# A change to a kernel

A Trainium2 kernel in raw Bass. Each change is traced through the code before it is run; then its result is given, and at the end why.

## The inputs

From the reference program:

~~~python
kernel_name = 'mk_adj_preln_d2_adj_r2_d65c6b'
~~~

The reference program's inputs, by name, type and shape:

~~~text
x: float32 [128, 120, 512]
adj: float32 [120, 120]
L0_gnn_W1: float32 [512, 128]
L0_gnn_b1: float32 [128]
L0_gnn_W2: float32 [128, 512]
L0_gnn_b2: float32 [512]
L0_gnn_g_w: float32 [128, 120]
L0_gnn_g_b: float32 [128]
L0_gnn_th_w: float32 [128, 120]
L0_gnn_th_b: float32 [128]
L0_gnn_ph_w: float32 [128, 120]
L0_gnn_ph_b: float32 [128]
L0_gnn_wo_w: float32 [120, 128]
L0_gnn_wo_b: float32 [120]
L0_gnn_bn_gamma: float32 [120]
L0_gnn_bn_beta: float32 [120]
L0_gnn_bn_mean: float32 [120]
L0_gnn_bn_var: float32 [120]
L1_gnn_bias: float32 [512]
~~~

## The kernel

This version passes the check below. Parts that the changes do not touch are left out, as marked.

~~~python
import concourse.bass as bass
from concourse import mybir
from contextlib import ExitStack
def spectral_attention_mix(
    nc, x, adj, W1, b1, W2, b2, g_w, g_b, th_w, th_b, ph_w, ph_b,
    wo_w, wo_b, bn_gamma, bn_beta, bn_mean, bn_var, l1_bias, out,
):
    F32 = mybir.dt.float32
    F32R = mybir.dt.float32r
    ALU = mybir.AluOpType
    ACT = mybir.ActivationFunctionType
    AX = mybir.AxisListType
    B, N, D = x.shape
    H = W1.shape[1]
    C = g_w.shape[0]
    M = D // 2
    KC = D // 128
    MC = M // 128
    NA = N + 1
    EPS = 1e-5
    STEPS = N - 2
    HALF = N // 2
    F = 8
    PASSES = 5
    LO, HI = -0.0113, 2.0127
    GRID = (HI - LO) / (N * F)
    LEAF = N // 8
    TOL = 8 * 2.0 ** -24 * 1.27
    SCALE = 2.0 ** 30
    ROUNDS = 7
    PER = (N - 1) // ROUNDS
    ctx = ExitStack()
    with ctx:
        def sb(name, shape, dtype=F32):
            return ctx.enter_context(nc.sbuf_tensor(name, shape, dtype))
        def sem(name):
            return ctx.enter_context(nc.semaphore(name))
        bank = [ctx.enter_context(nc.psum_tensor(f"bank{i}", [128, 512], F32)) for i in range(8)]
        ones = sb("ones", [128, 128])
        ident = sb("ident", [128, 128])
        ident15 = sb("ident15", [128, 128])
        after = sb("after", [128, 2 * N + 1])
# ... lines 43 to 47 left out
        half = sb("half", [128, 2])
        adj_s = sb("adj_s", [N, N])
        w1_s = sb("w1_s", [128, KC, H])
        w2_s = sb("w2_s", [H, D])
        b2_s = sb("b2_s", [N, D])
        b1_s = sb("b1_s", [H, 1])
        gwb = sb("gwb", [C, NA])
        phb = sb("phb", [C, NA])
        thb = sb("thb", [C, NA])
        gwT = sb("gwT", [NA, C])
        phT = sb("phT", [NA, C])
        gwT2 = [sb(f"gwT{p}", [NA, C], F32R) for p in "HL"]
        phT2 = [sb(f"phT{p}", [NA, C], F32R) for p in "HL"]
        wo_s = sb("wo_s", [N, C])
        wos = sb("wos", [N, C])
        nodes = sb("nodes", [N, 5])
        mixW = sb("mixW", [NA, N])
        U = sb("U", [N, N])
        UTI = sb("UTI", [NA, N])
        UTI2 = [sb(f"UTI{p}", [NA, N], F32R) for p in "HL"]
        VT = sb("VT", [C, N])
        x4 = sb("x4", [N, 4, D])
        xl = sb("xl", [N, 2, D])
        h2 = sb("h2", [N, 2, D])
        hT = sb("hT", [128, 2, KC * N])
        P_all = sb("P_all", [N, B * H])
        P_s = sb("P_s", [N, 2, H])
        h1T = sb("h1T", [H, N])
        x2 = sb("x2", [N, 2, D])
        x2H = sb("x2H", [NA, 4, D], F32R)
        x2L = sb("x2L", [NA, 4, D], F32R)
        phi = sb("phi", [C, M])
        g_s = sb("g_s", [C, M])
        qH = sb("qH", [NA, M], F32R)
        qL = sb("qL", [NA, M], F32R)
        VgH = sb("VgH", [128, 2, MC * N], F32R)
        VgL = sb("VgL", [128, 2, MC * N], F32R)
        p2 = sb("p2", [128, 2, KC, M])
        pTH = sb("pTH", [128, MC, D], F32R)
        pTL = sb("pTL", [128, MC, D], F32R)
        nmx = sb("nmx", [128, 2, KC])
        rsum = sb("rsum", [128, 2, KC])
        rinv = sb("rinv", [128, 2, KC])
        xp = sb("xp", [N, 4, D])
        hp = sb("hp", [NA, 2, D])
        o2 = sb("o2", [N, 2, D])
        st1 = sb("st1", [N, 2, 6])
        st2 = sb("st2", [N, 2, 6])
        mv1 = sb("mv1", [N, 2, 2])
        mv2 = sb("mv2", [N, 2, 2])
        ln1 = sb("ln1", [N, 2, 5])
        sums = sb("sums", [N, 2, 2])
        perD = sb("perD", [128, 2])
        ln2 = sb("ln2", [N, 2, 4])
        eps = sb("eps", [128, 1])
        neg1 = sb("neg1", [128, 1])
        A = sb("A", [N, N])
# ... lines 105 to 117 left out
        sc = sb("sc", [N, 40])
# ... lines 119 to 124 left out
        DD = sb("DD", [N, N, 2])
# ... lines 126 to 141 left out
        S = sb("S", [N, N])
        QT = sb("QT", [N, N])
# ... lines 144 to 146 left out
        IB = sb("IB", [N, NA])
# ... lines 148 to 171 left out
        x_loaded = [sem(f"x_loaded{i}") for i in range(4)]
# ... lines 173 to 178 left out
        h1_ready = sem("h1_ready")
        x2_done = sem("x2_done")
        x2_ready = sem("x2_ready")
        x2H_ready = sem("x2H_ready")
        x2L_ready = sem("x2L_ready")
        qL_ready = sem("qL_ready")
        pTL_ready = sem("pTL_ready")
        VgL_ready = sem("VgL_ready")
        phi_done = sem("phi_done")
        phi_pooled = sem("phi_pooled")
# ... lines 189 to 191 left out
        q_ready = sem("q_ready")
# ... lines 193 to 196 left out
        exp_done = sem("exp_done")
        inv_ready = sem("inv_ready")
        p_ready2 = sem("p_ready2")
        p_scaled = sem("p_scaled")
        pT_done = sem("pT_done")
        pT_ready = sem("pT_ready")
        r_done = sem("r_done")
        xp_ready = sem("xp_ready")
        st1_done = sem("st1_done")
        mv1_ready = sem("mv1_ready")
        nm1_ready = sem("nm1_ready")
        st2_done = sem("st2_done")
        mv2_ready = sem("mv2_ready")
        nm2_ready = sem("nm2_ready")
        hp_ready = sem("hp_ready")
        mix_done = sem("mix_done")
        out_added = sem("out_added")
        out_saved = [sem(f"out_saved{i}") for i in range(2)]
        pool_ln = sem("pool_ln")
        U4 = 4
        FIRST, LAST = 6, B + 4
        TURNS = (B - 1 - FIRST) // U4
        AFTER = FIRST + U4 * TURNS
        class Batch:
            def __init__(self, j, n):
                self.j, self.n = j, n
            def exists(self):
                return self.j is not None or 0 <= self.n < B
            def plus(self, k):
                return Batch(self.j, self.n + k)
            def count(self, times=1, more=0):
                whole = times * (self.n + 1) + more
                return whole if self.j is None else self.j * (U4 * times) + whole
            def turn(self, slots, by=16):
                whole = by * (self.n // slots + 1)
                return whole if self.j is None else self.j * (U4 // slots * by) + whole
            def of(self, a):
                return a[self.n] if self.j is None else a[bass.ds(self.j * U4 + self.n, 1)].rearrange("a n d -> (a n) d")
        def arrived(t, s):
            return (t - s) * 8 + 16
        def wait(eng, event, value):
            if not isinstance(value, int) or value > 0:
                eng.wait_ge(event, value)
        def steps(eng, body, first=0):
            for s in range(first, FIRST):
                body(Batch(None, s))
            with eng.Fori(0, TURNS) as j:
                for u in range(U4):
                    body(Batch(j, FIRST + u))
            for s in range(AFTER, LAST):
                body(Batch(None, s))
        block = ctx.enter_context(nc.Block())
        CONSTS = 18
        LOADS = 19
        HH = 20
        mark = {}
        @block.vector
        def _(dve):
            at = {"base": 0, "n": 0, "i": None, "per": 0}
            def here():
                if at["i"] is None:
                    return at["base"] + at["n"]
                return at["i"] * at["per"] + (at["base"] + at["n"])
            def step(ins):
                at["n"] += 1
                ins.then_inc(v, 1)
            def link(ins):
                step(ins)
                dve.wait_ge(v, here())
            def settle():
                dve.wait_ge(v, here())
# ... lines 268 to 274 left out
            def ttr(out_, a, b, acc, first=0.0):
                return dve.tensor_tensor_reduce(out=out_, in0=a, in1=b, scale=1.0, scalar=first,
                                                op0=ALU.mult, op1=ALU.add, accum_out=acc)
            def stt(out_, a, s_, b, op0, op1):
                return dve.scalar_tensor_tensor(out=out_, in0=a, scalar=s_, in1=b, op0=op0, op1=op1)
            def c1(k, w=1):
                return sc[:, k:k + w]
            I_N = ident[0:N, 0:N]
            AT = bank[0][0:N, 0:N]
# ... lines 284 to 314 left out
            def take_row(k, s, src):
                link(dve.tensor_tensor(ar[:, s, :], src, masks[:, s, 0, :], op=ALU.mult))
                ttr(junk[:, :], ar[:, s, :], ar[:, s, :], c1(s), 1e-30).then_inc(norm2_ready, 1)
            def take_entries(k, s):
                step(ttr(junk2[:, :], ar[:, s, :], I_N, acol[:, :]))
                step(dve.tensor_copy(c1(20), ar[:, s, bass.ds(k + 1, 1)]))
                step(dve.tensor_copy(c1(21), ident[0:N, bass.ds(k + 1, 1)]))
            def take_sign():
                step(dve.tensor_scalar(c1(2), c1(20), 0.0, 2.0, ALU.is_ge, ALU.mult))
# ... lines 324 to 394 left out
            STEP, LOW = c1(22), c1(23)
# ... lines 396 to 477 left out
            def t7(r):
                return k7[:, r, 0:7]
# ... lines 480 to 502 left out
            def choose(out_, flag, a, b):
                link(dve.tensor_tensor(c1(32), a, b, op=ALU.subtract))
                link(stt(out_, c1(32), flag, b, ALU.mult, ALU.add))
            def cut(r, k):
                return k7[:, r, k - 1:k]
# ... lines 508 to 537 left out
            step(dve.tensor_copy(VT[:, :], bank[0][0:C, 0:N]))
            step(dve.tensor_copy(UTI[:, :], bank[3][0:NA, 0:N]))
            settle()
            for whole, (high, low) in ((gwT, gwT2), (phT, phT2), (UTI, UTI2)):
                link(dve.tensor_copy(high[:, :], whole[:, :]))
                step(dve.tensor_tensor(low[:, :], whole[:, :], high[:, :], op=ALU.subtract))
            mark['weights'] = here()
            settle()
            def norm_stats(b, src, st, mv, st_done, mv_ready):
                dve.bn_stats(st[:, b.n % 2, :], src).then_inc(st_done, 1)
                dve.wait_ge(st_done, b.count())
                dve.memset(sc[:, 36:37], 0.0)
                dve.bn_aggr(mv[:, b.n % 2, :], st[:, b.n % 2, :]).then_inc(mv_ready, 1)
            def pool_pairs(b, src, dst, done, pooled, used):
                dve.wait_ge(done, b.count())
                wait(dve, used, b.count(more=-1))
                dve.tensor_reduce(dst[:, :], src[0:C, :].rearrange("p (m two) -> p m two", two=2),
                                  AX.X, ALU.max).then_inc(pooled, 1)
            def row_max(b, k):
                s = b.n % 2
                dve.wait_ge(f_done, b.count(2, k - 1))
                dve.tensor_reduce(nmx[:, s, 2 * k:2 * k + 2], bank[4 + k][:, :].rearrange("p (c m) -> p c m", c=2),
                                  AX.X, ALU.max, negate=True).then_inc(nmax_ready, 1)
            def vector_step(a):
                b, c, d, e = a.plus(-1), a.plus(-2), a.plus(-3), a.plus(-4)
                if b.exists():
                    pool_pairs(b, bank[0], phi, phi_done, phi_pooled, q_done)
                    pool_pairs(b, bank[1], g_s, g_done, g_pooled, vg_done)
                if c.exists():
                    s = c.n % 2
                    dve.wait_ge(exp_done, c.count(4))
                    dve.reciprocal(rinv[:, s, :], rsum[:, s, :]).then_inc(inv_ready, 1)
                    dve.wait_ge(inv_ready, c.count())
                    for k in range(2):
                        last = dve.tensor_scalar(p2[:, s, k, :], p2[:, s, k, :], rinv[:, s, k:k + 1], None, ALU.mult)
                    last.then_inc(p_ready2, 1)
                if d.exists():
                    dve.wait_ge(xp_ready, d.count())
                    norm_stats(d, xp[:, d.n % 4, :], st2, mv2, st2_done, mv2_ready)
                if a.exists():
                    dve.wait_ge(x2_done, a.count())
                    dve.tensor_tensor(x2[:, a.n % 2, :], bank[2][0:N, :], b2_s[:, :], op=ALU.add).then_inc(x2_ready, 1)
                if b.exists():
                    dve.wait_ge(q_ready, b.count())
                    dve.tensor_tensor(qL[:, :], bank[6][0:NA, 0:M], qH[:, :], op=ALU.subtract).then_inc(qL_ready, 1)
                    dve.wait_ge(vg_ready, b.count())
                    dve.tensor_tensor(VgL[:, b.n % 2, :], bank[0][:, 0:MC * N], VgH[:, b.n % 2, :], op=ALU.subtract).then_inc(VgL_ready, 1)
                if c.exists():
                    for m in range(MC):
                        dve.wait_ge(pT_ready, c.count(2, m - 1))
                        dve.tensor_tensor(pTL[:, m, :], bank[4 + m][:, :], pTH[:, m, :], op=ALU.subtract).then_inc(pTL_ready, 1)
                if e.exists():
                    s = e.n % 2
                    dve.wait_ge(mix_done, e.count())
                    if e.j is not None or e.n >= 2:
                        dve.wait_ge(out_saved[s], e.plus(-2).turn(2))
                    dve.tensor_tensor(o2[:, s, :], bank[7][0:N, :], xp[:, e.n % 4, :], op=ALU.add).then_inc(out_added, 1)
                if c.exists():
                    dve.wait_ge(x_loaded[c.n % 4], c.turn(4))
                    dve.wait_ge(r_done, c.count())
                    dve.tensor_tensor(xp[:, c.n % 4, :], bank[3][0:N, :], x4[:, c.n % 4, :], op=ALU.add).then_inc(xp_ready, 1)
                if b.exists():
                    row_max(b, 0)
                    row_max(b, 1)
            steps(dve, vector_step)
        @block.sync
        def _(sp):
            def load(dst, src):
                sp.dma_start(dst, src).then_inc(loaded, 16)
            def column(a):
                return a.rearrange("(n a) -> n a", a=1)
            load(adj_s[:, :], adj)
            for j, a in enumerate((wo_b, bn_gamma, bn_beta, bn_mean, bn_var)):
                load(nodes[:, j:j + 1], column(a))
            load(wo_s[:, :], wo_w)
            for dst, w, bias in ((gwb, g_w, g_b), (phb, ph_w, ph_b), (thb, th_w, th_b)):
                load(dst[:, 0:N], w)
                load(dst[:, N:NA], column(bias))
            load(w1_s[:, :, :], W1.rearrange("(k p) h -> p k h", p=128))
            load(w2_s[:, :], W2)
            load(b1_s[:, :], column(b1))
            load(b2_s[:, :], b2.partition_broadcast(N))
            for i in range(2):
                load(hp[N:NA, i, :], l1_bias.rearrange("(a n) -> a n", a=1))
            def load_x(b):
                sp.dma_start(x4[:, b.n % 4, :], b.of(x)).then_inc(x_loaded[b.n % 4], 16)
            for t in range(2):
                sp.dma_start(xl[:, t, :], x[t]).then_inc(xl_loaded[t], 16)
            with sp.Fori(2, B - 1, 2) as i:
                for s in range(2):
                    sp.wait_ge(h_ready, i + s - 1)
                    sp.dma_start(xl[:, s, :], x[bass.ds(i + s, 1)].rearrange("a n d -> (a n) d")).then_inc(xl_loaded[s], 16)
            for i in range(4):
                load_x(Batch(None, i))
            def transfer_step(a):
                c, e = a.plus(-2), a.plus(-4)
                if e.exists():
                    sp.wait_ge(out_added, e.count())
                    sp.dma_start(e.of(out), o2[:, e.n % 2, :]).then_inc(out_saved[e.n % 2], 16)
                if c.exists() and a.plus(2).exists():
                    sp.wait_ge(xp_ready, c.count())
                    load_x(a.plus(2))
            steps(sp, transfer_step)
            for i in range(2):
                sp.wait_ge(out_saved[i], 16 * (B // 2))
        @block.gpsimd
        def _(pool):
            pool.memset(ones[:, :], 1.0).then_inc(const, 1)
            pool.memset(half[:, 0:1], 0.5).then_inc(const, 1)
            pool.memset(half[:, 1:2], -0.5).then_inc(const, 1)
            pool.memset(mixW[:, :], 1.0).then_inc(const, 1)
            pool.memset(x2H[:, :, :].bitcast(F32), 1.0).then_inc(const, 1)
            pool.memset(x2L[:, :, :].bitcast(F32), 0.0).then_inc(const, 1)
# ... lines 651 to 670 left out
            for dst, first, pattern, mult in ((jcol, 0, [[0, 1]], 1), (grid, 1, [[1, F]], F), (fvec, 1, [[1, F]], 0)):
                pool.iota(dst[:, :], pattern=pattern, base=first, channel_multiplier=mult,
                          allow_small_or_imprecise_dtypes=True).then_inc(const, 1)
            def power(dst, src, e, n, counted):
                pool.wait_ge(pow_in, n)
                pool.tensor_tensor(out=dst, in0=src, in1=half[0:N, e:e + 1], op=ALU.pow).then_inc(counted, 1)
            pool.wait_ge(const, CONSTS)
            power(sc[:, 14:15], sc[:, 13:14], 1, 1, powed)
            power(sc[:, 9:10], sc[:, 8:9], 1, 2, powed)
            def factors(s, n, mv, ln, nm_ready, nth):
                pool.tensor_tensor(out=ln[:, s, 3:4], in0=mv[:, s, 0:1], in1=neg1[0:N, :], op=ALU.mult)
                pool.tensor_tensor(out=ln[:, s, 0:1], in0=mv[:, s, 1:2], in1=eps[0:N, :], op=ALU.add).then_inc(nm_ready, 1)
                pool.wait_ge(nm_ready, nth(1))
                pool.tensor_tensor(out=ln[:, s, 1:2], in0=ln[:, s, 0:1], in1=half[0:N, 1:2], op=ALU.pow).then_inc(nm_ready, 1)
                pool.wait_ge(nm_ready, nth(2))
                pool.tensor_tensor(out=ln[:, s, 2:3], in0=ln[:, s, 3:4], in1=ln[:, s, 1:2], op=ALU.mult).then_inc(nm_ready, 1)
            def root(t, s):
                pool.wait_ge(norm2_ready, t + 1)
                pool.tensor_tensor(out=sc[:, 5:6], in0=sc[:, s:s + 1], in1=half[0:N, 0:1], op=ALU.pow).then_inc(norm_ready, 1)
            def mean(t, s):
                pool.wait_ge(sum_ready, t + 1)
                pool.tensor_tensor(out=ln1[:, s, 3:4], in0=sums[:, s, 0:1], in1=perD[0:N, 1:2], op=ALU.mult).then_inc(mean_ready, 1)
            def batch_factors(t, s):
                pool.wait_ge(ssq_ready, t + 1)
                pool.tensor_tensor(out=ln1[:, s, 0:1], in0=sums[:, s, 1:2], in1=perD[0:N, 0:1], op=ALU.mult).then_inc(nm1_ready, 1)
                pool.wait_ge(nm1_ready, t * 4 + 1)
                pool.tensor_tensor(out=ln1[:, s, 4:5], in0=ln1[:, s, 0:1], in1=eps[0:N, :], op=ALU.add).then_inc(nm1_ready, 1)
                pool.wait_ge(nm1_ready, t * 4 + 2)
                pool.tensor_tensor(out=ln1[:, s, 1:2], in0=ln1[:, s, 4:5], in1=half[0:N, 1:2], op=ALU.pow).then_inc(nm1_ready, 1)
                pool.wait_ge(nm1_ready, t * 4 + 3)
                pool.tensor_tensor(out=ln1[:, s, 2:3], in0=ln1[:, s, 3:4], in1=ln1[:, s, 1:2], op=ALU.mult).then_inc(nm1_ready, 1)
# ... lines 702 to 715 left out
            batch_factors(B - 1, 1)
            power(sc[:, 19:20], sc[:, 18:19], 1, 3, powed)
            def factors_step(a):
                d = a.plus(-3)
                if d.exists():
                    pool.wait_ge(mv2_ready, d.count())
                    factors(d.n % 2, d, mv2, ln2, nm2_ready, lambda k: d.count(3, k - 3))
                if a.exists():
                    pool.wait_ge(x2H_ready, a.count())
                    pool.tensor_tensor(out=x2L[0:N, a.n % 4, :], in0=x2[:, a.n % 2, :], in1=x2H[0:N, a.n % 4, :],
                                       op=ALU.subtract).then_inc(x2L_ready, 1)
            steps(pool, factors_step)
        @block.scalar
        def _(act):
            act.preload_act_table(ACT.Exp)
            act.wait_ge(const, CONSTS)
            def select_row(k, s):
                act.activation(onehot[:, s, :], ident[0:N, bass.ds(k, 1)].broadcast_to([N, N]), ACT.Copy).then_inc(hot_ready, 1)
            def select_entries(k, s):
                act.activation(masks[:, s, 0, :], after[0:N, bass.ds(N - k, N)], ACT.Copy)
                act.activation(masks[:, s, 1, :], spike[0:N, bass.ds(N - k, N)], ACT.Copy).then_inc(masks_ready, 1)
            def sum_batch(t, s):
                act.wait_ge(xl_loaded[s], arrived(t, s))
                act.activation(h2[:, s, :], xl[:, s, :], ACT.Copy, accum_out=sums[:, s, 0:1]).then_inc(sum_ready, 1)
# ... lines 740 to 743 left out
            def keep_product(t, s):
                act.wait_ge(P_done, t + 1)
                act.activation(P_all[:, bass.ds(t * H, H)], bank[5][0:N, 0:H], ACT.Copy).then_inc(P_kept, 1)
            def keep_transpose(t, s):
                act.wait_ge(hT_done, t + 1)
                act.activation(hT[:, s, :], bank[4][:, 0:KC * N], ACT.Copy).then_inc(hT_ready, 1)
            def normalise(t, s):
                act.wait_ge(nm1_ready, t * 4 + 4)
                act.activation(h2[:, s, :], xl[:, s, :], ACT.Relu, bias=ln1[:, s, 2:3], scale=ln1[:, s, 1:2]).then_inc(h_ready, 1)
# ... lines 753 to 784 left out
            keep_product(B - 2, 0)
            keep_product(B - 1, 1)
            act.wait_ge(loaded, 16 * LOADS)
            def normalised(b, dst, src, ln, nm_ready, ready):
                s = b.n % 2
                act.wait_ge(nm_ready, b.count(3))
                act.activation(dst, src, ACT.Relu, bias=ln[:, s, 2:3], scale=ln[:, s, 1:2]).then_inc(ready, 1)
            def take_product(a):
                if a.exists():
                    wait(act, h1_done, a.count(more=-2))
                    at = a.n * H if a.j is None else a.j * (U4 * H) + a.n * H
                    act.activation(P_s[:, a.n % 2, :], P_all[:, bass.ds(at, H)], ACT.Copy).then_inc(P_ready, 1)
            act.wait_ge(P_kept, B)
            take_product(Batch(None, 0))
            def exponential(b, k):
                s = b.n % 2
                if k % 2 == 0:
                    act.wait_ge(nmax_ready, b.count(2, k // 2 - 1))
                act.activation(p2[:, s, k, :], bank[4 + k // 2][:, k % 2 * M:(k % 2 + 1) * M], ACT.Exp,
                               bias=nmx[:, s, k:k + 1], accum_out=rsum[:, s, k:k + 1]).then_inc(exp_done, 1)
            def scalar_step(a):
                b, c, d, n = a.plus(-1), a.plus(-2), a.plus(-3), a.plus(1)
                if a.exists():
                    act.wait_ge(h1_done, a.count())
                    wait(act, x2_done, a.count(more=-1))
                    act.activation(h1T[:, :], bank[2][0:H, 0:N], ACT.Relu, bias=b1_s[:, :]).then_inc(h1_ready, 1)
                if c.exists():
                    exponential(c, KC - 1)
                take_product(n)
                if c.exists():
                    act.wait_ge(inv_ready, c.count())
                    for k in range(2, KC):
                        s = c.n % 2
                        last = act.activation(p2[:, s, k, :], p2[:, s, k, :], ACT.Copy, scale=rinv[:, s, k:k + 1])
                    last.then_inc(p_scaled, 1)
                if b.exists():
                    act.wait_ge(q_done, b.count())
                    wait(act, f_done, b.count(2, -2))
                    act.activation(qH[:, :], bank[6][0:NA, 0:M], ACT.Copy).then_inc(q_ready, 1)
                    act.wait_ge(vg_done, b.count())
                    act.activation(VgH[:, b.n % 2, :], bank[0][:, 0:MC * N], ACT.Copy).then_inc(vg_ready, 1)
                if c.exists():
                    for m in range(MC):
                        act.wait_ge(pT_done, c.count(2, m - 1))
                        wait(act, r_done, c.count(more=-1))
                        act.activation(pTH[:, m, :], bank[4 + m][:, :], ACT.Copy).then_inc(pT_ready, 1)
                if a.exists():
                    act.wait_ge(x2_ready, a.count())
                    act.activation(x2H[0:N, a.n % 4, :], x2[:, a.n % 2, :], ACT.Copy).then_inc(x2H_ready, 1)
                if d.exists():
                    wait(act, mix_done, d.count(more=-2))
                    normalised(d, hp[0:N, d.n % 2, :], xp[:, d.n % 4, :], ln2, nm2_ready, hp_ready)
                if b.exists():
                    for k in range(KC - 1):
                        exponential(b, k)
            steps(act, scalar_step)
        @block.tensor
        def _(te):
            def mm(dst, lhsT, rhs):
                return te.matmul(dst, lhsT, rhs, start=True, stop=True)
            def mm3(dst, left, right, stop=True):
                (lH, lL), (rH, rL) = left, right
                te.matmul(dst, lH, rH, start=True, stop=False)
                te.matmul(dst, lH, rL, start=False, stop=False)
                return te.matmul(dst, lL, rH, start=False, stop=stop)
# ... lines 850 to 863 left out
            def rotate(k, s, first=False):
                if not first:
                    te.wait_ge(Q_ready, k)
                mm(bank[1][0:N, 0:N], ucol[:, s:s + 1].broadcast_to([N, N]), QT[:, :]).then_inc(qu_done, 1)
# ... lines 868 to 874 left out
            def transpose(t, s):
                te.wait_ge(h_ready, t + 1)
                if not (isinstance(t, int) and t == 0):
                    te.wait_ge(hT_ready, t)
                for k in range(KC):
                    last = te.transpose(bank[4][:, k * N:(k + 1) * N], h2[:, s, k * 128:(k + 1) * 128], ident[0:N, 0:N])
                last.then_inc(hT_done, 1)
# ... lines 882 to 911 left out
            te.wait_ge(v, mark['u0'])
            mm(bank[0][0:N, 0:N], U0[:, :], U0[:, :]).then_inc(pe, 1)
            te.wait_ge(v, mark['ns'])
            mm(bank[1][0:N, 0:N], UT0[:, :], NSw[:, :])
            mm(bank[2][0:N, 0:N], NSw[:, :], UT0[:, :]).then_inc(pe, 1)
            te.wait_ge(v, mark['u'])
            mm(bank[3][0:NA, 0:N], IB[:, :], UTI[0:N, :])
            mm(bank[0][0:C, 0:N], wos[:, :], UTI[0:N, :]).then_inc(pe, 1)
            te.wait_ge(v, mark['weights'])
            def tensor_step(a):
                b, c, e = a.plus(-1), a.plus(-2), a.plus(-4)
                if b.exists():
                    wait(te, VgL_ready, c.count())
                    te.wait_ge(x2L_ready, b.count())
                    x2_b = (x2H[:, b.n % 4, :], x2L[:, b.n % 4, :])
                    mm3(bank[0][0:C, :], [w[:, :] for w in phT2], x2_b).then_inc(phi_done, 1)
                    mm3(bank[1][0:C, :], [w[:, :] for w in gwT2], x2_b).then_inc(g_done, 1)
                if a.exists():
                    te.wait_ge(P_ready, a.count())
                    mm(bank[2][0:H, 0:N], P_s[:, a.n % 2, :], U[:, :]).then_inc(h1_done, 1)
                if c.exists():
                    wait(te, xp_ready, c.count(more=-1))
                    mm3(bank[3][0:N, :], [w[:, :] for w in UTI2], (x2H[:, c.n % 4, :], x2L[:, c.n % 4, :]), stop=False)
                if b.exists():
                    te.wait_ge(phi_pooled, b.count())
                    mm(bank[6][0:NA, 0:M], thb[:, :], phi[:, :]).then_inc(q_done, 1)
                if a.exists():
                    te.wait_ge(h1_ready, a.count())
                    mm(bank[2][0:N, :], h1T[:, :], w2_s[:, :]).then_inc(x2_done, 1)
                if b.exists():
                    te.wait_ge(g_pooled, b.count())
                    for m in range(MC):
                        last = mm(bank[0][:, m * N:(m + 1) * N], g_s[:, m * 128:(m + 1) * 128], VT[:, :])
                    last.then_inc(vg_done, 1)
                if c.exists():
                    te.wait_ge(p_ready2, c.count())
                    te.wait_ge(p_scaled, c.count())
                    for m in range(MC):
                        for k in range(KC):
                            last = te.transpose(bank[4 + m][:, k * 128:(k + 1) * 128],
                                                p2[:, c.n % 2, k, m * 128:(m + 1) * 128], ident[:, :])
                        last.then_inc(pT_done, 1)
                if e.exists():
                    te.wait_ge(hp_ready, e.count())
                    wait(te, out_added, e.count(more=-1))
                    mm(bank[7][0:N, :], mixW[:, :], hp[:, e.n % 2, :]).then_inc(mix_done, 1)
                if c.exists():
                    for m in range(MC):
                        at = slice(m * N, (m + 1) * N)
                        te.wait_ge(pT_ready, c.count(2, m - 1))
                        te.matmul(bank[3][0:N, :], VgH[:, c.n % 2, at], pTH[:, m, :], start=False, stop=False)
                        te.matmul(bank[3][0:N, :], VgL[:, c.n % 2, at], pTH[:, m, :], start=False, stop=False)
                    for m in range(MC):
                        at = slice(m * N, (m + 1) * N)
                        te.wait_ge(pTL_ready, c.count(2, m - 1))
                        last = te.matmul(bank[3][0:N, :], VgH[:, c.n % 2, at], pTL[:, m, :], start=False, stop=m == MC - 1)
                    last.then_inc(r_done, 1)
                if b.exists():
                    te.wait_ge(qL_ready, b.count())
                    for l in range(KC):
                        at = slice(l * 128, (l + 1) * 128)
                        last = mm3(bank[4 + l // 2][:, l % 2 * M:(l % 2 + 1) * M],
                                   (x2H[:, b.n % 4, at], x2L[:, b.n % 4, at]), (qH[:, :], qL[:, :]))
                        if l % 2:
                            last.then_inc(f_done, 1)
            steps(te, tensor_step)
_INS = ['x', 'adj', 'L0_gnn_W1', 'L0_gnn_b1', 'L0_gnn_W2', 'L0_gnn_b2', 'L0_gnn_g_w', 'L0_gnn_g_b', 'L0_gnn_th_w',
        'L0_gnn_th_b', 'L0_gnn_ph_w', 'L0_gnn_ph_b', 'L0_gnn_wo_w', 'L0_gnn_wo_b', 'L0_gnn_bn_gamma',
        'L0_gnn_bn_beta', 'L0_gnn_bn_mean', 'L0_gnn_bn_var', 'L1_gnn_bias']
_OUTS = [((128, 120, 512), 'float32')]
def kernel(**inputs):
# ... lines 983 to 988 left out
    for name in _INS:
        a = _np.ascontiguousarray(inputs[name])
        arrays[f"in_{name}_dram"] = a
        args.append(nc.dram_tensor(f"in_{name}_dram", a.shape, _mybir.dt.from_np(a.dtype), kind="ExternalInput").ap())
    for i, (shape, dtype) in enumerate(_OUTS):
        dt = _mybir.dt.from_np(_np.dtype(dtype))
        args.append(nc.dram_tensor(f"out_{i}_dram", shape, dt, kind="ExternalOutput").ap())
# ... lines 996 to 999 left out
~~~

## The check

Each version is built for the chip and then run in the instruction-level simulator with its race detector on. The run must end, and the outputs must be finite and agree with the reference within bounds. A version can fail by a data race, a semaphore race, a deadlock, NaN or inf, wrong values, a read of memory that it has not written, or a refusal by the build. The simulator fills memory that was never written with NaN and refuses most reads of bytes that still belong to an earlier tile. The race detector takes semaphore waits and drains, with what follows from them, as order. Queue order serves between TensorE's matmuls and transposes, except in the row-tile case below; on another engine it does not order a compute instruction's write after an earlier compute instruction's read, whatever the distance. It also counts as data races, when nothing orders them, two engines on one PSUM bank and 32-partition quadrant, reads included; two matmuls from different row tiles of one tiling mode into one bank and quadrant; and two Pool instructions in which different Q7 cores both read or both write the same 16 partitions, the cores being counted from each operand's start partition. A wait on an engine's compute instruction covers its earlier compute instructions. Most reads of SBUF or PSUM bytes last written under another tensor's name are refused, padding included.

## Change 1, to the kernel above

~~~diff
--- before.py
+++ after.py
@@ -49,6 +49,7 @@
         adj_s = sb("adj_s", [N, N])
         w1_s = sb("w1_s", [128, KC, H])
         w2_s = sb("w2_s", [H, D])
+        w22 = [sb(f"w2{p}", [H, D], F32R) for p in "HL"]
         b2_s = sb("b2_s", [N, D])
         b1_s = sb("b1_s", [H, 1])
         gwb = sb("gwb", [C, NA])
@@ -62,6 +63,7 @@
         wos = sb("wos", [N, C])
         nodes = sb("nodes", [N, 5])
         mixW = sb("mixW", [NA, N])
+        mixW2 = [sb(f"mixW{p}", [NA, N], F32R) for p in "HL"]
         U = sb("U", [N, N])
         UTI = sb("UTI", [NA, N])
         UTI2 = [sb(f"UTI{p}", [NA, N], F32R) for p in "HL"]
@@ -73,7 +75,8 @@
         P_all = sb("P_all", [N, B * H])
         P_s = sb("P_s", [N, 2, H])
         h1T = sb("h1T", [H, N])
-        x2 = sb("x2", [N, 2, D])
+        h1T2 = [sb(f"h1T{p}", [H, N], F32R) for p in "HL"]
+        x2 = h2
         x2H = sb("x2H", [NA, 4, D], F32R)
         x2L = sb("x2L", [NA, 4, D], F32R)
         phi = sb("phi", [C, M])
@@ -90,15 +93,13 @@
         rinv = sb("rinv", [128, 2, KC])
         xp = sb("xp", [N, 4, D])
         hp = sb("hp", [NA, 2, D])
-        o2 = sb("o2", [N, 2, D])
-        st1 = sb("st1", [N, 2, 6])
-        st2 = sb("st2", [N, 2, 6])
-        mv1 = sb("mv1", [N, 2, 2])
-        mv2 = sb("mv2", [N, 2, 2])
+        hpH = sb("hpH", [NA, 2, D], F32R)
+        hpL = sb("hpL", [NA, 2, D], F32R)
+        o2 = xl
         ln1 = sb("ln1", [N, 2, 5])
         sums = sb("sums", [N, 2, 2])
         perD = sb("perD", [128, 2])
-        ln2 = sb("ln2", [N, 2, 4])
+        ln2 = sb("ln2", [N, 2, 5])
         eps = sb("eps", [128, 1])
         neg1 = sb("neg1", [128, 1])
         A = sb("A", [N, N])
@@ -182,6 +183,10 @@
         x2H_ready = sem("x2H_ready")
         x2L_ready = sem("x2L_ready")
         qL_ready = sem("qL_ready")
+        h1H_ready = sem("h1H_ready")
+        h1L_ready = sem("h1L_ready")
+        hpH_ready = sem("hpH_ready")
+        hpL_ready = sem("hpL_ready")
         pTL_ready = sem("pTL_ready")
         VgL_ready = sem("VgL_ready")
         phi_done = sem("phi_done")
@@ -202,19 +207,17 @@
         pT_ready = sem("pT_ready")
         r_done = sem("r_done")
         xp_ready = sem("xp_ready")
-        st1_done = sem("st1_done")
-        mv1_ready = sem("mv1_ready")
         nm1_ready = sem("nm1_ready")
-        st2_done = sem("st2_done")
-        mv2_ready = sem("mv2_ready")
         nm2_ready = sem("nm2_ready")
+        mean2_ready = sem("mean2_ready")
+        ssq2_ready = sem("ssq2_ready")
         hp_ready = sem("hp_ready")
         mix_done = sem("mix_done")
         out_added = sem("out_added")
         out_saved = [sem(f"out_saved{i}") for i in range(2)]
         pool_ln = sem("pool_ln")
         U4 = 4
-        FIRST, LAST = 6, B + 4
+        FIRST, LAST = 8, B + 6
         TURNS = (B - 1 - FIRST) // U4
         AFTER = FIRST + U4 * TURNS
         class Batch:
@@ -538,16 +541,11 @@
             step(dve.tensor_copy(VT[:, :], bank[0][0:C, 0:N]))
             step(dve.tensor_copy(UTI[:, :], bank[3][0:NA, 0:N]))
             settle()
-            for whole, (high, low) in ((gwT, gwT2), (phT, phT2), (UTI, UTI2)):
+            for whole, (high, low) in ((gwT, gwT2), (phT, phT2), (UTI, UTI2), (w2_s, w22), (mixW, mixW2)):
                 link(dve.tensor_copy(high[:, :], whole[:, :]))
                 step(dve.tensor_tensor(low[:, :], whole[:, :], high[:, :], op=ALU.subtract))
             mark['weights'] = here()
             settle()
-            def norm_stats(b, src, st, mv, st_done, mv_ready):
-                dve.bn_stats(st[:, b.n % 2, :], src).then_inc(st_done, 1)
-                dve.wait_ge(st_done, b.count())
-                dve.memset(sc[:, 36:37], 0.0)
-                dve.bn_aggr(mv[:, b.n % 2, :], st[:, b.n % 2, :]).then_inc(mv_ready, 1)
             def pool_pairs(b, src, dst, done, pooled, used):
                 dve.wait_ge(done, b.count())
                 wait(dve, used, b.count(more=-1))
@@ -558,44 +556,50 @@
                 dve.wait_ge(f_done, b.count(2, k - 1))
                 dve.tensor_reduce(nmx[:, s, 2 * k:2 * k + 2], bank[4 + k][:, :].rearrange("p (c m) -> p c m", c=2),
                                   AX.X, ALU.max, negate=True).then_inc(nmax_ready, 1)
+            def keep_low_transpose(d, m):
+                dve.wait_ge(pT_ready, d.count(2, m - 1))
+                dve.tensor_tensor(pTL[:, m, :], bank[6 + m][:, :], pTH[:, m, :], op=ALU.subtract).then_inc(pTL_ready, 1)
             def vector_step(a):
-                b, c, d, e = a.plus(-1), a.plus(-2), a.plus(-3), a.plus(-4)
+                b, c, d, g = a.plus(-1), a.plus(-2), a.plus(-3), a.plus(-6)
                 if b.exists():
                     pool_pairs(b, bank[0], phi, phi_done, phi_pooled, q_done)
+                if d.exists():
+                    keep_low_transpose(d, 0)
+                if b.exists():
                     pool_pairs(b, bank[1], g_s, g_done, g_pooled, vg_done)
+                if d.exists():
+                    keep_low_transpose(d, 1)
+                if a.exists():
+                    dve.wait_ge(h1H_ready, a.count())
+                    dve.tensor_tensor(h1T2[1][:, :], h1T[:, :], h1T2[0][:, :], op=ALU.subtract).then_inc(h1L_ready, 1)
+                if b.exists():
+                    dve.wait_ge(q_ready, b.count())
+                    dve.tensor_tensor(qL[:, :], bank[6][0:NA, 0:M], qH[:, :], op=ALU.subtract).then_inc(qL_ready, 1)
                 if c.exists():
                     s = c.n % 2
                     dve.wait_ge(exp_done, c.count(4))
                     dve.reciprocal(rinv[:, s, :], rsum[:, s, :]).then_inc(inv_ready, 1)
                     dve.wait_ge(inv_ready, c.count())
-                    for k in range(2):
+                    for k in range(KC):
                         last = dve.tensor_scalar(p2[:, s, k, :], p2[:, s, k, :], rinv[:, s, k:k + 1], None, ALU.mult)
                     last.then_inc(p_ready2, 1)
-                if d.exists():
-                    dve.wait_ge(xp_ready, d.count())
-                    norm_stats(d, xp[:, d.n % 4, :], st2, mv2, st2_done, mv2_ready)
                 if a.exists():
                     dve.wait_ge(x2_done, a.count())
                     dve.tensor_tensor(x2[:, a.n % 2, :], bank[2][0:N, :], b2_s[:, :], op=ALU.add).then_inc(x2_ready, 1)
+                if d.exists():
+                    dve.wait_ge(x_loaded[d.n % 4], d.turn(4))
+                    dve.wait_ge(r_done, d.count())
+                    dve.scalar_tensor_tensor(out=xp[:, d.n % 4, :], in0=bank[3][0:N, :], scalar=1.0, in1=x4[:, d.n % 4, :],
+                                             op0=ALU.mult, op1=ALU.add, accum_out=sums[:, d.n % 2, 0:1]).then_inc(xp_ready, 1)
+                if g.exists():
+                    s = g.n % 2
+                    dve.wait_ge(mix_done, g.count())
+                    if g.j is not None or g.n >= 2:
+                        dve.wait_ge(out_saved[s], g.plus(-2).turn(2))
+                    dve.tensor_tensor(o2[:, s, :], bank[7][0:N, :], xp[:, g.n % 4, :], op=ALU.add).then_inc(out_added, 1)
                 if b.exists():
-                    dve.wait_ge(q_ready, b.count())
-                    dve.tensor_tensor(qL[:, :], bank[6][0:NA, 0:M], qH[:, :], op=ALU.subtract).then_inc(qL_ready, 1)
                     dve.wait_ge(vg_ready, b.count())
                     dve.tensor_tensor(VgL[:, b.n % 2, :], bank[0][:, 0:MC * N], VgH[:, b.n % 2, :], op=ALU.subtract).then_inc(VgL_ready, 1)
-                if c.exists():
-                    for m in range(MC):
-                        dve.wait_ge(pT_ready, c.count(2, m - 1))
-                        dve.tensor_tensor(pTL[:, m, :], bank[4 + m][:, :], pTH[:, m, :], op=ALU.subtract).then_inc(pTL_ready, 1)
-                if e.exists():
-                    s = e.n % 2
-                    dve.wait_ge(mix_done, e.count())
-                    if e.j is not None or e.n >= 2:
-                        dve.wait_ge(out_saved[s], e.plus(-2).turn(2))
-                    dve.tensor_tensor(o2[:, s, :], bank[7][0:N, :], xp[:, e.n % 4, :], op=ALU.add).then_inc(out_added, 1)
-                if c.exists():
-                    dve.wait_ge(x_loaded[c.n % 4], c.turn(4))
-                    dve.wait_ge(r_done, c.count())
-                    dve.tensor_tensor(xp[:, c.n % 4, :], bank[3][0:N, :], x4[:, c.n % 4, :], op=ALU.add).then_inc(xp_ready, 1)
                 if b.exists():
                     row_max(b, 0)
                     row_max(b, 1)
@@ -630,13 +634,13 @@
             for i in range(4):
                 load_x(Batch(None, i))
             def transfer_step(a):
-                c, e = a.plus(-2), a.plus(-4)
-                if e.exists():
-                    sp.wait_ge(out_added, e.count())
-                    sp.dma_start(e.of(out), o2[:, e.n % 2, :]).then_inc(out_saved[e.n % 2], 16)
-                if c.exists() and a.plus(2).exists():
-                    sp.wait_ge(xp_ready, c.count())
-                    load_x(a.plus(2))
+                d, g = a.plus(-3), a.plus(-6)
+                if g.exists():
+                    sp.wait_ge(out_added, g.count())
+                    sp.dma_start(g.of(out), o2[:, g.n % 2, :]).then_inc(out_saved[g.n % 2], 16)
+                if d.exists() and a.plus(1).exists():
+                    sp.wait_ge(xp_ready, d.count())
+                    load_x(a.plus(1))
             steps(sp, transfer_step)
             for i in range(2):
                 sp.wait_ge(out_saved[i], 16 * (B // 2))
@@ -677,13 +681,6 @@
             pool.wait_ge(const, CONSTS)
             power(sc[:, 14:15], sc[:, 13:14], 1, 1, powed)
             power(sc[:, 9:10], sc[:, 8:9], 1, 2, powed)
-            def factors(s, n, mv, ln, nm_ready, nth):
-                pool.tensor_tensor(out=ln[:, s, 3:4], in0=mv[:, s, 0:1], in1=neg1[0:N, :], op=ALU.mult)
-                pool.tensor_tensor(out=ln[:, s, 0:1], in0=mv[:, s, 1:2], in1=eps[0:N, :], op=ALU.add).then_inc(nm_ready, 1)
-                pool.wait_ge(nm_ready, nth(1))
-                pool.tensor_tensor(out=ln[:, s, 1:2], in0=ln[:, s, 0:1], in1=half[0:N, 1:2], op=ALU.pow).then_inc(nm_ready, 1)
-                pool.wait_ge(nm_ready, nth(2))
-                pool.tensor_tensor(out=ln[:, s, 2:3], in0=ln[:, s, 3:4], in1=ln[:, s, 1:2], op=ALU.mult).then_inc(nm_ready, 1)
             def root(t, s):
                 pool.wait_ge(norm2_ready, t + 1)
                 pool.tensor_tensor(out=sc[:, 5:6], in0=sc[:, s:s + 1], in1=half[0:N, 0:1], op=ALU.pow).then_inc(norm_ready, 1)
@@ -716,14 +713,28 @@
             batch_factors(B - 1, 1)
             power(sc[:, 19:20], sc[:, 18:19], 1, 3, powed)
             def factors_step(a):
-                d = a.plus(-3)
-                if d.exists():
-                    pool.wait_ge(mv2_ready, d.count())
-                    factors(d.n % 2, d, mv2, ln2, nm2_ready, lambda k: d.count(3, k - 3))
+                e, f = a.plus(-4), a.plus(-5)
+                if e.exists():
+                    s = e.n % 2
+                    pool.wait_ge(xp_ready, e.count())
+                    pool.tensor_tensor(out=ln2[:, s, 3:4], in0=sums[:, s, 0:1], in1=perD[0:N, 1:2], op=ALU.mult).then_inc(mean2_ready, 1)
+                if f.exists():
+                    pool.wait_ge(hpH_ready, f.count())
+                    pool.tensor_tensor(out=hpL[:, f.n % 2, :], in0=hp[:, f.n % 2, :], in1=hpH[:, f.n % 2, :],
+                                       op=ALU.subtract).then_inc(hpL_ready, 1)
                 if a.exists():
                     pool.wait_ge(x2H_ready, a.count())
                     pool.tensor_tensor(out=x2L[0:N, a.n % 4, :], in0=x2[:, a.n % 2, :], in1=x2H[0:N, a.n % 4, :],
                                        op=ALU.subtract).then_inc(x2L_ready, 1)
+                if e.exists():
+                    pool.wait_ge(ssq2_ready, e.count())
+                    pool.tensor_tensor(out=ln2[:, s, 0:1], in0=sums[:, s, 1:2], in1=perD[0:N, 0:1], op=ALU.mult).then_inc(nm2_ready, 1)
+                    pool.wait_ge(nm2_ready, e.count(4, -3))
+                    pool.tensor_tensor(out=ln2[:, s, 4:5], in0=ln2[:, s, 0:1], in1=eps[0:N, :], op=ALU.add).then_inc(nm2_ready, 1)
+                    pool.wait_ge(nm2_ready, e.count(4, -2))
+                    pool.tensor_tensor(out=ln2[:, s, 1:2], in0=ln2[:, s, 4:5], in1=half[0:N, 1:2], op=ALU.pow).then_inc(nm2_ready, 1)
+                    pool.wait_ge(nm2_ready, e.count(4, -1))
+                    pool.tensor_tensor(out=ln2[:, s, 2:3], in0=ln2[:, s, 3:4], in1=ln2[:, s, 1:2], op=ALU.mult).then_inc(nm2_ready, 1)
             steps(pool, factors_step)
         @block.scalar
         def _(act):
@@ -785,10 +796,6 @@
             keep_product(B - 2, 0)
             keep_product(B - 1, 1)
             act.wait_ge(loaded, 16 * LOADS)
-            def normalised(b, dst, src, ln, nm_ready, ready):
-                s = b.n % 2
-                act.wait_ge(nm_ready, b.count(3))
-                act.activation(dst, src, ACT.Relu, bias=ln[:, s, 2:3], scale=ln[:, s, 1:2]).then_inc(ready, 1)
             def take_product(a):
                 if a.exists():
                     wait(act, h1_done, a.count(more=-2))
@@ -803,39 +810,43 @@
                 act.activation(p2[:, s, k, :], bank[4 + k // 2][:, k % 2 * M:(k % 2 + 1) * M], ACT.Exp,
                                bias=nmx[:, s, k:k + 1], accum_out=rsum[:, s, k:k + 1]).then_inc(exp_done, 1)
             def scalar_step(a):
-                b, c, d, n = a.plus(-1), a.plus(-2), a.plus(-3), a.plus(1)
+                b, c, e, f, n = a.plus(-1), a.plus(-2), a.plus(-4), a.plus(-5), a.plus(1)
                 if a.exists():
                     act.wait_ge(h1_done, a.count())
                     wait(act, x2_done, a.count(more=-1))
                     act.activation(h1T[:, :], bank[2][0:H, 0:N], ACT.Relu, bias=b1_s[:, :]).then_inc(h1_ready, 1)
-                if c.exists():
-                    exponential(c, KC - 1)
-                take_product(n)
-                if c.exists():
-                    act.wait_ge(inv_ready, c.count())
-                    for k in range(2, KC):
-                        s = c.n % 2
-                        last = act.activation(p2[:, s, k, :], p2[:, s, k, :], ACT.Copy, scale=rinv[:, s, k:k + 1])
-                    last.then_inc(p_scaled, 1)
+                    act.wait_ge(h1_ready, a.count())
+                    act.activation(h1T2[0][:, :], h1T[:, :], ACT.Copy).then_inc(h1H_ready, 1)
                 if b.exists():
                     act.wait_ge(q_done, b.count())
                     wait(act, f_done, b.count(2, -2))
                     act.activation(qH[:, :], bank[6][0:NA, 0:M], ACT.Copy).then_inc(q_ready, 1)
+                if f.exists():
+                    s = f.n % 2
+                    wait(act, mix_done, f.count(more=-2))
+                    act.wait_ge(nm2_ready, f.count(4))
+                    act.activation(hp[0:N, s, :], xp[:, f.n % 4, :], ACT.Relu, bias=ln2[:, s, 2:3],
+                                   scale=ln2[:, s, 1:2]).then_inc(hp_ready, 1)
+                    act.wait_ge(hp_ready, f.count())
+                    act.activation(hpH[:, s, :], hp[:, s, :], ACT.Copy).then_inc(hpH_ready, 1)
+                take_product(n)
+                if e.exists():
+                    act.wait_ge(mean2_ready, e.count())
+                    act.activation(hp[0:N, e.n % 2, :], xp[:, e.n % 4, :], ACT.Square, bias=ln2[:, e.n % 2, 3:4],
+                                   accum_out=sums[:, e.n % 2, 1:2]).then_inc(ssq2_ready, 1)
+                if a.exists():
+                    act.wait_ge(x2_ready, a.count())
+                    act.activation(x2H[0:N, a.n % 4, :], x2[:, a.n % 2, :], ACT.Copy).then_inc(x2H_ready, 1)
+                if b.exists():
                     act.wait_ge(vg_done, b.count())
                     act.activation(VgH[:, b.n % 2, :], bank[0][:, 0:MC * N], ACT.Copy).then_inc(vg_ready, 1)
                 if c.exists():
                     for m in range(MC):
                         act.wait_ge(pT_done, c.count(2, m - 1))
                         wait(act, r_done, c.count(more=-1))
-                        act.activation(pTH[:, m, :], bank[4 + m][:, :], ACT.Copy).then_inc(pT_ready, 1)
-                if a.exists():
-                    act.wait_ge(x2_ready, a.count())
-                    act.activation(x2H[0:N, a.n % 4, :], x2[:, a.n % 2, :], ACT.Copy).then_inc(x2H_ready, 1)
-                if d.exists():
-                    wait(act, mix_done, d.count(more=-2))
-                    normalised(d, hp[0:N, d.n % 2, :], xp[:, d.n % 4, :], ln2, nm2_ready, hp_ready)
+                        act.activation(pTH[:, m, :], bank[6 + m][:, :], ACT.Copy).then_inc(pT_ready, 1)
                 if b.exists():
-                    for k in range(KC - 1):
+                    for k in range(KC):
                         exponential(b, k)
             steps(act, scalar_step)
         @block.tensor
@@ -919,7 +930,7 @@
             mm(bank[0][0:C, 0:N], wos[:, :], UTI[0:N, :]).then_inc(pe, 1)
             te.wait_ge(v, mark['weights'])
             def tensor_step(a):
-                b, c, e = a.plus(-1), a.plus(-2), a.plus(-4)
+                b, c, d, g = a.plus(-1), a.plus(-2), a.plus(-3), a.plus(-6)
                 if b.exists():
                     wait(te, VgL_ready, c.count())
                     te.wait_ge(x2L_ready, b.count())
@@ -929,51 +940,56 @@
                 if a.exists():
                     te.wait_ge(P_ready, a.count())
                     mm(bank[2][0:H, 0:N], P_s[:, a.n % 2, :], U[:, :]).then_inc(h1_done, 1)
-                if c.exists():
-                    wait(te, xp_ready, c.count(more=-1))
-                    mm3(bank[3][0:N, :], [w[:, :] for w in UTI2], (x2H[:, c.n % 4, :], x2L[:, c.n % 4, :]), stop=False)
+                if d.exists():
+                    wait(te, xp_ready, d.count(more=-1))
+                    mm3(bank[3][0:N, :], [w[:, :] for w in UTI2], (x2H[:, d.n % 4, :], x2L[:, d.n % 4, :]), stop=False)
                 if b.exists():
                     te.wait_ge(phi_pooled, b.count())
+                    wait(te, pTL_ready, d.count(2, -1))
                     mm(bank[6][0:NA, 0:M], thb[:, :], phi[:, :]).then_inc(q_done, 1)
+                if d.exists():
+                    te.wait_ge(pT_ready, d.count(2))
+                    for m in range(MC):
+                        at = slice(m * N, (m + 1) * N)
+                        te.matmul(bank[3][0:N, :], VgH[:, d.n % 2, at], pTH[:, m, :], start=False, stop=False)
+                        te.matmul(bank[3][0:N, :], VgL[:, d.n % 2, at], pTH[:, m, :], start=False, stop=False)
+                    for m in range(MC):
+                        at = slice(m * N, (m + 1) * N)
+                        te.wait_ge(pTL_ready, d.count(2, m - 1))
+                        last = te.matmul(bank[3][0:N, :], VgH[:, d.n % 2, at], pTL[:, m, :], start=False, stop=m == MC - 1)
+                    last.then_inc(r_done, 1)
                 if a.exists():
-                    te.wait_ge(h1_ready, a.count())
-                    mm(bank[2][0:N, :], h1T[:, :], w2_s[:, :]).then_inc(x2_done, 1)
+                    te.wait_ge(h1L_ready, a.count())
+                    mm3(bank[2][0:N, :], [h[:, :] for h in h1T2], [w[:, :] for w in w22]).then_inc(x2_done, 1)
+                if g.exists():
+                    te.wait_ge(hpL_ready, g.count())
+                    if d.exists():
+                        wait(te, pTL_ready, d.count(2))
+                    else:
+                        wait(te, out_added, g.count(more=-1))
+                    mm3(bank[7][0:N, :], [w[:, :] for w in mixW2], (hpH[:, g.n % 2, :], hpL[:, g.n % 2, :])).then_inc(mix_done, 1)
                 if b.exists():
                     te.wait_ge(g_pooled, b.count())
                     for m in range(MC):
                         last = mm(bank[0][:, m * N:(m + 1) * N], g_s[:, m * 128:(m + 1) * 128], VT[:, :])
                     last.then_inc(vg_done, 1)
-                if c.exists():
-                    te.wait_ge(p_ready2, c.count())
-                    te.wait_ge(p_scaled, c.count())
-                    for m in range(MC):
-                        for k in range(KC):
-                            last = te.transpose(bank[4 + m][:, k * 128:(k + 1) * 128],
-                                                p2[:, c.n % 2, k, m * 128:(m + 1) * 128], ident[:, :])
-                        last.then_inc(pT_done, 1)
-                if e.exists():
-                    te.wait_ge(hp_ready, e.count())
-                    wait(te, out_added, e.count(more=-1))
-                    mm(bank[7][0:N, :], mixW[:, :], hp[:, e.n % 2, :]).then_inc(mix_done, 1)
-                if c.exists():
-                    for m in range(MC):
-                        at = slice(m * N, (m + 1) * N)
-                        te.wait_ge(pT_ready, c.count(2, m - 1))
-                        te.matmul(bank[3][0:N, :], VgH[:, c.n % 2, at], pTH[:, m, :], start=False, stop=False)
-                        te.matmul(bank[3][0:N, :], VgL[:, c.n % 2, at], pTH[:, m, :], start=False, stop=False)
-                    for m in range(MC):
-                        at = slice(m * N, (m + 1) * N)
-                        te.wait_ge(pTL_ready, c.count(2, m - 1))
-                        last = te.matmul(bank[3][0:N, :], VgH[:, c.n % 2, at], pTL[:, m, :], start=False, stop=m == MC - 1)
-                    last.then_inc(r_done, 1)
-                if b.exists():
                     te.wait_ge(qL_ready, b.count())
+                    wait(te, exp_done, c.count(4))
                     for l in range(KC):
                         at = slice(l * 128, (l + 1) * 128)
                         last = mm3(bank[4 + l // 2][:, l % 2 * M:(l % 2 + 1) * M],
                                    (x2H[:, b.n % 4, at], x2L[:, b.n % 4, at]), (qH[:, :], qL[:, :]))
                         if l % 2:
                             last.then_inc(f_done, 1)
+                if c.exists():
+                    te.wait_ge(p_ready2, c.count())
+                    for m in range(MC):
+                        if m == 1 and g.exists():
+                            te.wait_ge(out_added, g.count())
+                        for k in range(KC):
+                            last = te.transpose(bank[6 + m][:, k * 128:(k + 1) * 128],
+                                                p2[:, c.n % 2, k, m * 128:(m + 1) * 128], ident[:, :])
+                        last.then_inc(pT_done, 1)
             steps(te, tensor_step)
 _INS = ['x', 'adj', 'L0_gnn_W1', 'L0_gnn_b1', 'L0_gnn_W2', 'L0_gnn_b2', 'L0_gnn_g_w', 'L0_gnn_g_b', 'L0_gnn_th_w',
         'L0_gnn_th_b', 'L0_gnn_ph_w', 'L0_gnn_ph_b', 'L0_gnn_wo_w', 'L0_gnn_wo_b', 'L0_gnn_bn_gamma',
~~~

### Trace

1. Hunks in order.
 - Allocations: adds `w22`, `mixW2`, `h1T2`, `hpH`, `hpL`. `x2 = h2` and `o2 = xl` become aliases. `st1`, `st2`, `mv1`, `mv2` go, and `ln2` grows to 5 columns.
 - Semaphores: adds `h1H_ready`, `h1L_ready`, `hpH_ready`, `hpL_ready`, `mean2_ready`, `ssq2_ready`; four go. `FIRST, LAST = 8, B + 6`.
 - Vector: splits of `w2_s` and `mixW`; low transposes and xp move to d (−3), output to g (−6); all four p2 chunks are scaled here; xp takes `accum_out`.
 - Sync: store for g, load for a+1.
 - Pool: mean and variance for e (−4), `hpL` for f (−5).
 - Scalar: `h1T2[0]`, Square for e, hp/hpH for f, four exponentials for b, pTH from banks 6 and 7.
 - Tensor: split products, transposes into banks 6 and 7 at the end of the step, product r for d.

2. Loop bounds. The output shape gives B=128, N=120, D=512, so KC=4, MC=2. TURNS=(127-8)//4=29 and AFTER=124. In the loop a runs 8..123: g starts at 2, and a+1 ends at 124, below 128. The tail runs 124..133, where g=127. `d.turn(4)` for d=5 gives 16*(1+1), the second load of slot 1. Loads 0..3 come first and step 3 loads 4 after `xp_ready` of 0, the same slot. Step 126 loads 127. `out_saved` ends at 16*64. The counts agree.

3. Aliases. Does the first write of `x2` meet old uses of h2? Step 0 waits `x2_done` 1, which follows all prologue transposes in the TensorE stream, and those waited `h_ready`. Matmuls complete in program order as the Trainium skill's TensorE page says. The first `o2` write comes at step 6, after `mix_done`. The reads of xl by `normalise` precede `h_ready`, and `arrived` orders the loads before them. In steady state `x2[a%2]` is rewritten after `x2_done(a)`, and TensorE had waited `x2L_ready` of a-1, so Pool's and ScalarE's reads of a-2 are over. Closed.

4. New first reads. `w22` and `mixW2` are written before `mark['weights']`, and TensorE waits on it. The `LOADS` count is 1+5+1+6+1+1+1+1+2=19. VectorE's wait on `loaded` and the last writer of `mixW` are in left-out lines, so that part is not shown. hp row N is loaded by DMA; ScalarE waits `16 * LOADS` before copying all 121 rows to `hpH`, and Pool reads hp after `hpH_ready`.

5. h1 chain. ScalarE writes h1T after `x2_done` of a-1, waits its own `h1_ready`, writes `h1T2[0]`; VectorE writes the low part; TensorE waits `h1L_ready`. Reuse of h1T, both halves and bank 2 is behind `x2_done(a-1)`. The next h1 product overwrites bank 2 only after `x2L_ready(a-1)`, hence after VectorE's bank read. Closed.

6. Bank 6. At step t=10: transposes of d=7 were left there at step 9. q for b=9 waits `pTL_ready` d.count(2,-1)=15, which is the m=0 subtraction of batch 7, itself after pTH. `qL_ready(9)` is awaited before the transposes of c=8. At t=129, b is absent, but r(126) waited both pTL counts, so the transposes of 127 are clear. Closed.

7. Bank 7. At t=10: g=4 waits `pTL_ready` 16, both halves of batch 7. The transposes for m=1 wait `out_added` 5. For t<6, g is absent and r(d) supplied the pTL wait. At t=130, d=127 exists and pTL is awaited. At t=131, d is absent and `out_added` for g-1 is awaited. VectorE reads after ScalarE through `pT_ready`, so no two engines meet in the bank.

8. Banks 4, 5 and p2. f for b waits `exp_done` c.count(4), four exponentials of c at the end of ScalarE's preceding step. Row maxima precede those through `nmax_ready`. Removed waits: `p_scaled` has no successor need, since VectorE scales k=0..3 and `p_ready2` follows the last. ScalarE rewrites p2 slot b%2 after `pT_done` of c, later than that of d. rsum and rinv are behind the same chain; for rinv VectorE also waits `pT_ready(d)`, later than batch c-2. Closed.

9. VgH has two slots, and r(d) reads slot b%2 during the same step. Does ScalarE overwrite it early? VgH(b) waits `vg_done(b)`, which is issued after r(d) on TensorE, so completion covers r(d). VgL(b) follows `vg_ready(b)`. pTH(c) waits r_done count c, which is batch d. pTL(d) follows VectorE's earlier wait on r_done(d-1). Closed.

10. xp has four slots: written at step d+3, last read by VectorE at d+6, rewritten at d+7. Queue order gives no write-after-read cover. `out_added(d)` is awaited by TensorE before the m=1 transposes of step d+6, and r_done at d+7 follows it. ScalarE's reads are before mix. Closed.

11. sums and ln2. `sums[:, s, 0:1]` for d+2 is written at step d+5. Pool's read gives `mean2_ready(d)`, awaited by ScalarE before x2H of step d+4, then x2L, then TensorE at d+5, then r_done. Prologue reads lie behind `nm1_ready` and `h_ready`. ln2 for e+2 is first written by Pool at step e+6; does anything order Pool's own last product of e? `hpH_ready(e)`, awaited by Pool at e+5, follows ScalarE's `nm2_ready` e.count(4). That closes it. The sequence of nm2 counts 4e+1..4e+4 matches four increments.

12. hp as Square scratch. Square for f+2 overwrites slot f%2 at step f+6. Pool's hpL(f) read it at step f+5, before issuing the fourth `nm2_ready` of f+1, which ScalarE awaits at step f+6 before Square. hpH(f+2) waits mix_done count f+1, covering batch f. Closed. Pool operands all start at partition 0, so cores keep their own partitions.

13. Deadlock walk at t=10. TensorE: phi, g, h1, UTI part, q, r(7), x2 product, mix(4), Vg, f, transposes(8). VectorE: phi pool, low 0, g pool, low 1, h1 low, qL, scaling, x2, xp, o2, VgL, row max. ScalarE: h1, qH, hp(5), `take_product(11)`, Square(6), x2H, VgH, pTH(8), exponentials. r(7) needs low halves whose pTH came at ScalarE step 9. mix(4) needs Pool step 9. Pool's nm2(6) needs Square(6), whose mean came first. TensorE's last wait, `out_added(4)`, needs mix(4), xp(7) and, through `out_saved`, the store of batch 2, all behind it. No cycle.

14. Legality and arithmetic. The xp instruction has one PSUM and one SBUF tensor, and its accumulator goes to SBUF. The removed statistics gave mean and variance; the new ones follow `batch_factors`, with `perD` filled in left-out lines. How the accumulator is seeded is not stated by the Trainium skill for this form; a plain sum is the ordinary meaning. Splitting high and low keeps all but the low-by-low term. Bank 3 keeps its open group while other banks are written.

15. Space. New tensors: w22 4096, mixW2 960, h1T2 960, hpH and hpL 8192, together 14208 bytes. Aliases free 8192, small ones some more, so growth is under 6 KiB. `DD` alone takes 115200 bytes and `P_all` depends on H, with many tensors left out, so the total cannot be formed. It remains an open risk.

16. Weighing. No unordered pair, cycle or unwritten read appears in printed lines. The riskiest new access is the m=1 transpose into bank 7 shared with mix; `te.wait_ge(out_added, g.count())` closes it, with `pTL_ready` on the other side. Residual risks are space and the accumulator form. The forecast is a pass.

Verdict before the run: it passes the check (chance of passing: 80 in 100).

### Result

The version passed the check.

## Why change 1 passed

A near version failed with a data race:

~~~text
PsumBankConflict: PSUM bank conflict (core 0): PE WRITE(bank7) and the earlier DVE READ(bank7) both use PSUM bank 7, partitions 0-31, and nothing orders them: the earlier instruction is DVE instruction #7332 and engine PE is only synchronized with DVE instructions through #7330.
Prior Instruction I-2686 : DVE TensorTensor wait:S[out_saved0]>=992 out=[dt.float32@xl_set:[[1024, 120], [1, 512]]] in=[dt.float32@bank7_set:[[512, 120], [1, 512]], dt.float32@xp_set:[[2048, 120], [1, 512]]] op=AluOpType.add  update:S[out_added]++1
[cut]
~~~

From that version to this one:

~~~diff
--- before.py
+++ after.py
@@ -964,5 +964,8 @@
                 if g.exists():
                     te.wait_ge(hpL_ready, g.count())
-                    wait(te, pTL_ready, d.count(2) if d.exists() else 2 * B)
+                    if d.exists():
+                        wait(te, pTL_ready, d.count(2))
+                    else:
+                        wait(te, out_added, g.count(more=-1))
                     mm3(bank[7][0:N, :], [w[:, :] for w in mixW2], (hpH[:, g.n % 2, :], hpL[:, g.n % 2, :])).then_inc(mix_done, 1)
                 if b.exists():
~~~

The weakest place is bank 7, shared by the m=1 transposes and the mix product. While `d` exists, `wait(te, pTL_ready, d.count(2))` is enough: VectorE subtracts batch d's low halves after its previous step's `o2` addition, so that wait covers the earlier read of bank 7.

The cover ends with `d`. At step 130, d is 127 and VectorE does its last low transpose, bringing `pTL_ready` to 256, and afterwards adds `o2` for g=124. At step 131, mix for g=125 needs an order after that addition. The near version waited for `2 * B`, also 256, a count reached before the read. This version waits `out_added` for `g.count(more=-1)`, 125, which is the increment of that addition.

The message fits: its DVE TensorTensor reads bank 7 and waits `out_saved0` >= 992, that is 16*62, which `g.plus(-2).turn(2)` gives for g=124. PE was synchronized only through DVE #7330, while the read is #7332. The PE instruction is not in the part of the message shown. No transpose is left after step 129, so the first PE write of bank 7 after that read is step 131's mix.

The deciding rule is the checker's: two engines on one PSUM bank and quadrant need an order. The Trainium skill's PSUM page makes an actual overlap a hardware collision. Whether the near version would overlap on a chip is not run.

The trace in hindsight. The forecast was right. Step 7 decided it: at t=131 `d` is absent and `out_added` for g-1 is awaited.

Step 11 is false at the tail: "awaited by ScalarE before x2H of step d+4" has no x2H for d=124 and 125, since a is then 128 and 129. There the order runs through the exponentials of 127 and `exp_done`, and through pTH of 127 and `pT_ready`.

Step 15 is false: "`DD` alone takes 115200 bytes"; per partition [N, N, 2] takes 120*2*4 = 960.

Steps 4 and 14 leaned on left-out lines and step 14 on a guess about the accumulator. The pass settles the space and accumulator doubts for the build and simulator only.

To carry over. When one semaphore wait covers another engine's later bank read only through the next step's work, trace the drain steps where that work no longer exists, and check that the substitute wait counts the read itself.
